# A change to a kernel

A Trainium2 kernel in raw Bass. Each change is traced through the code before it is run; then its result is given, and at the end why.

## The inputs

From the reference program:

~~~python
kernel_name = 'mk_seq_preln_d1_jaxref_r8_e99c20'
~~~

The reference program's inputs, by name, type and shape:

~~~text
L0_attn_hidden_size: float32 [2, 1024, 512]
L0_attn_Wq_c: float32 [192, 512]
L0_attn_bq_c: float32 [192]
L0_attn_Wq_up: float32 [6144, 192]
L0_attn_bq_up: float32 [6144]
L0_attn_Wkv_c: float32 [128, 512]
L0_attn_bkv_c: float32 [128]
L0_attn_Wkv_up: float32 [8192, 64]
L0_attn_bkv_up: float32 [8192]
L0_attn_Wo: float32 [512, 128]
L0_attn_bo: float32 [512]
L0_ffn_k0: bool [512, 512]
L0_ffn_s0: float32 []
L0_ffn_k1: bool [512, 512]
L0_ffn_s1: float32 []
L0_ffn_k2: bool [512, 512]
L0_ffn_s2: float32 []
~~~

## The kernel

This version passes the check below. Parts that the changes do not touch are left out, as marked.

~~~python
from contextlib import ExitStack
from functools import partial
import numpy as np
import concourse.bass as bass
from concourse import mybir
F32 = mybir.dt.float32
F32R = mybir.dt.float32r
F16 = mybir.dt.float16
U8 = mybir.dt.uint8
I32 = mybir.dt.int32
ACT = mybir.ActivationFunctionType
ALU = mybir.AluOpType
AX = mybir.AxisListType
ds = bass.ds
P = 128
NH = 32
NOPE, ROPE, VH = 128, 64, 128
QHEAD = NOPE + ROPE
QL, KVL = 192, 64
QB = QL - P
HID = 512
KT = HID // P
BATCH, SEQ = 2, 1024
TOK = BATCH * SEQ
TT = TOK // P
BLK = 512
NB = TOK // BLK
UN = BLK // P
KEYT = SEQ // P
NG = NB * NH
EPS = 1e-5
SCALE = float(1.0 / np.sqrt(QHEAD))
EXC = round(HID * 0.8)
INH = float(np.float32(-0.8 / (1.0 - 0.8)))
R_WK = QL
R_BK = R_WK + KVL
R_BQ = R_BK + 1
R_QR = R_BQ + 1
R_N = R_QR + 2 * ROPE
HG = 4
LIFT = float(12 * np.log(2.0))
NORM_MAX = 23.0
TINY = 1e-30
def f32(ap):
    return ap.bitcast(F32)
def prepare(nc, dram, keep):
    with ExitStack() as ctx:
        sb = lambda n, s, d=F32: ctx.enter_context(nc.sbuf_tensor(n, s, d))
        ps = lambda n: ctx.enter_context(nc.psum_tensor(n, [P, 512], F32))
        sem = lambda n: ctx.enter_context(nc.semaphore(n))
# ... lines 51 to 94 left out
        W = 66
        B0 = UN * KVL
        REACH, TERM, TOP = 3, 6, 7
# ... lines 98 to 100 left out
        block = ctx.enter_context(nc.Block())
        def turns(eng, head, turn):
            head(0)
            with eng.Fori(0, NB - 1) as n:
                turn(n, n + 1)
            turn(NB - 1, None)
        @block.gpsimd
        def _(pool):
            for free in (emptied, proj_out, latent_low, n_out, split_done, xn_used, xnL_ready, xnL_ready, *split_out):
                pool.sem_inc(free, 1)
            nc.gpsimd.memset(ident[:], 0.0).then_inc(const, 1)
            nc.gpsimd.memset(ones[:], 1.0).then_inc(const, 1)
            nc.gpsimd.memset(eps[:], EPS).then_inc(const, 1)
            nc.gpsimd.memset(scales[:], SCALE).then_inc(const, 1)
            nc.gpsimd.memset(ones_all[:], 1.0).then_inc(const, 1)
            pool.sem_inc(squared, 1)
            pool.wait_ge(const, 5)
            nc.gpsimd.affine_select(out=ident[:], in_=ident[:], compare_op=ALU.not_equal, fill=1.0, base=0,
                                    pattern=[[-1, P]], channel_multiplier=1).then_inc(const, 1)
            pool.wait_ge(wlH_ready, 1)
            pool.wait_ge(xn_ready, UN)
            for j in range(3):
                c = slice(j * P, (j + 1) * P)
                nc.gpsimd.tensor_tensor(wlL[:, :, c], wl[:, :, c], f32(wlH[:, :, c]), ALU.subtract).then_inc(wlL_ready, 1)
            def scale_rope(n, i):
                pool.wait_ge(raw_in[i], 16 * n + 16)
                pool.wait_ge(split_done, 2 * n + i + 1)
                nc.gpsimd.tensor_tensor(full[:, :, :, KVL:P], raw[i][:, :, R_QR:R_N].rearrange("p h (s c) -> p h s c", s=2),
                                        scales[:], ALU.mult).then_inc(rope_done, 1)
            def low_latents(n, which):
                tok = ds(n * BLK, BLK)
                for j in which:
                    src, rows, part = ((kvf, P, "kvT"), (qaf, P, "qa"), (qbf, P, "qb"))[j]
                    pool.wait_ge(proj_out, 3 * n + j + 2)
                    high = keep[part + "H"][0:rows, tok]
                    nc.gpsimd.tensor_tensor(keep[part + "L"][0:rows, tok], src[0:rows, :], high if j == 0 else f32(high),
                                            ALU.subtract).then_inc(latent_low, 1)
            nc.gpsimd.memset(wsum[:], 0.0).then_inc(wsum_clear, 1)
            nc.gpsimd.memset(f32(split[1][:, :, 0, :]), 0.0).then_inc(wsum_clear, 1)
            nc.gpsimd.memset(f32(split[1][0:QB, :, 2, :]), 0.0).then_inc(wsum_clear, 1)
            with pool.Fori(0, NB - 1) as n:
                scale_rope(n, 0)
                low_latents(n, range(3))
                scale_rope(n, 1)
            scale_rope(NB - 1, 0)
            low_latents(NB - 1, (0,))
            scale_rope(NB - 1, 1)
            low_latents(NB - 1, (1, 2))
        @block.sync
        def _(sp):
            def load(g, i):
                sp.dma_start(raw[i][:], dram["raw"][g].rearrange("p (h c) -> p h c", h=HG)).then_inc(raw_in[i], 16)
            def load_x(n):
                sp.wait_ge(x_in, 16 * n)
                sp.dma_start(x_all[:, UN * n:UN * (n + 1), :],
                             dram["x"][n * BLK:(n + 1) * BLK, :].rearrange("(t p) d -> p t d", p=P)).then_inc(x_in, 16)
            def store(g, i):
                sp.dma_start(dram["weff"][g].rearrange("h p c -> p h c"),
                             f32(split[i][:].rearrange("p h t c -> p h (t c)"))).then_inc(split_out[i], 16)
            for half, loaded in enumerate((x_half, x_in)):
                sp.dma_start(x_all[:, 2 * half:2 * half + 2, :],
                             dram["x"][2 * half * P:2 * (half + 1) * P, :].rearrange("(t p) d -> p t d", p=P)).then_inc(loaded, 16)
            sp.dma_start(wl[:], dram["wlT"].rearrange("(k p) c -> p k c", p=P)).then_inc(w_in, 16)
            sp.dma_start(pb[:], dram["pb"]).then_inc(w_in, 16)
            load_x(1)
            load(0, 0)
            load(1, 1)
            sp.dma_start(bqr[P - ROPE:P, :], dram["bqrT"]).then_inc(bias_in, 16)
            load_x(2)
            load_x(3)
            with sp.Fori(0, groups // 2 - 1) as g2:
                for i in range(2):
                    sp.wait_ge(half_done, 4 * g2 + 2 * i + 1)
                    load(2 * g2 + i + 2, i)
                    sp.wait_ge(split_done, 2 * g2 + i + 2)
                    store(2 * g2 + i, i)
            for i in range(2):
                sp.wait_ge(split_done, groups + i)
                store(groups - 2 + i, i)
            for i in range(2):
                sp.wait_ge(split_out[i], 16 * (groups // 2) + 1)
            for i in range(2):
                sp.dma_start(f32(keep["weff"][i][:].rearrange("p t c -> p (t c)")),
                             dram["weff_h"][i]).then_inc(keep["weff_in"][i], 16)
        @block.tensor
        def _(pe):
            mm = nc.tensor.matmul
            def turned(n, tiles):
                for t in tiles:
                    pe.wait_ge(xnL_ready, UN * n + t + 1)
                    pe.wait_ge(xn_ready, UN * n + t + 1)
                    for k in range(KT):
                        last = nc.tensor.transpose(psT[t % 2][:, k * P:(k + 1) * P], xn[:, t, k * P:(k + 1) * P], ident[:])
                    last.then_inc(xn_used, 1)
            def project(n, which):
                if 0 in which:
                    pe.wait_ge(xnL_ready, UN * n + UN + 2)
                    pe.wait_ge(proj_out, 3 * n + 1)
                for j in which:
                    out, c = (psA, psB, psC)[j], slice(j * P, (j + 1) * P)
                    pe.wait_ge(wlL_ready, j + 1)
                    for k in range(KT):
                        mm(out[:], wlH[:, k, c], xnH[:, k, :], start=(k == 0), stop=False)
                        mm(out[:], wlH[:, k, c], xnL[:, k, :], start=False, stop=False)
                        last = mm(out[:], wlL[:, k, c], xnH[:, k, :], start=False, stop=(k == KT - 1))
                    last.then_inc(proj_done, 1)
            def absorb(n, i):
                pe.wait_ge(raw_in[i], 16 * n + 16)
                pe.wait_ge(emptied, 2 * n + i + 1)
                for h in range(HG):
                    right = raw[i][:, h, R_WK:R_WK + W]
                    mm(vA[:, h, :], raw[i][:, h, 0:P], right, start=True, stop=True)
                    last = mm(vB[:, h, :], raw[i][:, h, P:R_BK], right, start=True, stop=True)
                last.then_inc(absorbed, 1)
            def head(n):
                pe.wait_ge(const, 6)
                turned(n, range(UN))
                pe.wait_ge(wabs_ready, 1)
                for k in range(KT):
                    last = mm(psN[:, B0:B0 + 1], wabs[:, k, 0:P], ones[:], start=(k == 0), stop=(k == KT - 1))
                last.then_inc(bound_done, 1)
            def turn_back(n):
                for u in range(UN):
                    last = nc.tensor.transpose(psN[:, u * KVL:(u + 1) * KVL], kvf[0:KVL, u * P:(u + 1) * P], ident[0:KVL, 0:KVL])
                last.then_inc(n_done, 1)
# ... lines 226 to 251 left out
            pe.wait_ge(q_step, 1)
            mm(psA[0:NH, 0:1], bqk[:], ones[:], start=True, stop=True).then_inc(bsum_done, 1)
            banks = (psT[0], psT[1], psE, psF)
            for n in range(NB):
# ... lines 256 to 260 left out
                mm(out, wcBHL[:], keep["qbH"][:, tok], start=False, stop=False)
                mm(out, wcBHL[:], keep["qbL"][:, tok], start=False, stop=True).then_inc(cT_done, 1)
                if n == 1:
                    pe.wait_ge(q_step, REACH)
                    pe.wait_ge(n_out, NB + 1)
                    mm(psN[:, B0 + 1:B0 + 2], ones_all[:], reach[:, 0:1], start=True, stop=True).then_inc(reach_done, 1)
                if n == 2:
                    pe.wait_ge(q_step, TERM)
                    pe.wait_ge(proj_out, 3 * NB)
                    mm(psB[0:1, 0:P], term[:], ident[:], start=True, stop=True).then_inc(term_turned, 1)
            pe.wait_ge(q_step, TOP)
            mm(psN[:, B0 + 2:B0 + 3], ones_all[0:1, :], top[0:1, :], start=True, stop=True).then_inc(top_spread, 1)
            for n in range(NB):
                pe.wait_ge(cT_out, n + 1)
# ... lines 275 to 278 left out
        def _(act):
            def deviation(n):
                act.wait_ge(stats, 2 * UN * n + 2 * UN)
                nc.scalar.activation(std[:], mv[:, :, 1], ACT.Sqrt, bias=eps[:]).then_inc(std_done, 1)
            def read_turned(n, tiles):
                for t in tiles:
                    act.wait_ge(xn_used, UN * n + t + 2)
                    nc.scalar.activation(xnH[:, :, t * P:(t + 1) * P], psT[t % 2][:].rearrange("p (k c) -> p k c", k=KT),
                                         ACT.Copy).then_inc(xnH_ready, 1)
            def read_absorbed(n, i):
                g = 2 * n + i
                act.wait_ge(absorbed, g + 1)
                act.wait_ge(split_done, g + 1)
                heads = ds(g * HG, HG)
                nc.scalar.activation(full[:, :, 0, 0:KVL], vA[:, :, 0:KVL], ACT.Copy, scale=SCALE)
                nc.scalar.activation(full[0:QB, :, 1, 0:KVL], vB[0:QB, :, 0:KVL], ACT.Copy, scale=SCALE)
                nc.scalar.activation(wcA[:, heads], vA[:, :, KVL], ACT.Copy, scale=SCALE)
                nc.scalar.activation(wcB[0:QB, heads], vB[0:QB, :, KVL], ACT.Copy, scale=SCALE)
                nc.scalar.activation(keep["beff"][0:KVL, heads], vB[QB:P, :, KVL + 1], ACT.Copy,
                                     scale=SCALE).then_inc(emptied, 1)
            def head(n):
                act.wait_ge(const, 5)
                nc.scalar.activation(bsum[:], eps[:], ACT.Sqrt)
                deviation(n)
                act.wait_ge(w_in, 32)
                nc.scalar.activation(wlH[:], wl[:], ACT.Copy).then_inc(wlH_ready, 1)
                nc.scalar.activation(wabs[:, :, 0:P], wl[:, :, 0:P], ACT.Abs).then_inc(wabs_ready, 1)
                nc.scalar.activation(pbabs[:], pb[:], ACT.Abs).then_inc(wabs_ready, 1)
                read_turned(n, range(UN))
                nc.scalar.activation(wabs[:, :, P:3 * P], wl[:, :, P:3 * P], ACT.Square).then_inc(wabs_ready, 1)
                act.wait_ge(wsum_clear, 3)
            def squares(g, i):
                act.wait_ge(split_done, g + 2)
                act.wait_ge(squared, 2 * g + 3)
                nc.scalar.activation(junk[0][:], f32(split[i][:, :, 0, :]), ACT.Square,
                                     accum_out=wsum[:, 0, ds(g + 1, 1)]).then_inc(squared, 1)
                nc.scalar.activation(junk[1][0:QB], f32(split[i][0:QB, :, 2, :]), ACT.Square,
                                     accum_out=wsum[0:QB, 1, ds(g + 1, 1)]).then_inc(squared, 1)
            def read_projected(n, which):
                tok = ds(n * BLK, BLK)
                for j in which:
                    out, src, hi = ((kvf, psA, "kvTH"), (qaf, psB, "qaH"), (qbf, psC, "qbH"))[j]
                    act.wait_ge(proj_done, 3 * n + j + 1)
                    if j == 0:
                        act.wait_ge(k_scaled, 1)
                    factor, bias = (scale[:, 0:1], kbias[:, 0:1]) if j == 0 else (1.0, pb[:, j:j + 1])
                    nc.scalar.activation(out[:], src[:], ACT.Identity, bias=bias, scale=factor)
                    nc.scalar.activation(keep[hi][:, tok], src[:], ACT.Identity, bias=bias, scale=factor).then_inc(proj_out, 1)
            def turn(n, nxt):
# ... lines 328 to 339 left out
                else:
# ... lines 341 to 347 left out
                    squares(2 * n + 1, 1)
            turns(act, head, turn)
            act.wait_ge(bsum_done, 1)
            nc.scalar.activation(bsum[0:NH, :], psA[0:NH, 0:1], ACT.Copy).then_inc(bsum_out, 1)
            act.wait_ge(bsum_out, 1)
            act.wait_ge(q_step, 2)
# ... lines 354 to 359 left out
        def _(dve):
            v = nc.vector
            def norm(n):
# ... lines 363 to 377 left out
                for t in range(UN):
                    v.tensor_scalar(xn[:, t, :], rows(t), mv[:, t, 0:1], rstd[:, t:t + 1],
                                    ALU.subtract, ALU.mult).then_inc(xn_ready, 1)
            def low_turned(n, tiles):
                for t in tiles:
                    dve.wait_ge(xnH_ready, UN * n + t + 1)
                    at = (slice(None), slice(None), slice(t * P, (t + 1) * P))
                    v.tensor_tensor(xnL[at], psT[t % 2][:].rearrange("p (k c) -> p k c", k=KT), f32(xnH[at]),
                                    ALU.subtract).then_inc(xnL_ready, 1)
            def split_absorbed(n, i):
                g = 2 * n + i
# ... lines 389 to 399 left out
                dve.wait_ge(half_done, 2 * g + 1)
                v.tensor_tensor(low, full[:, :, 0, :], f32(high), ALU.subtract)
                dve.wait_ge(half_done, 2 * g + 2)
                v.tensor_tensor(split[i][QB:P, :, 2, :], full[0:QB, :, 1, :], f32(split[i][0:QB, :, 2, :]),
                                ALU.subtract).then_inc(split_done, 1)
            def scales_of_latents():
                dve.wait_ge(bound_done, 1)
# ... lines 407 to 423 left out
            def reach_of_queries():
                dve.wait_ge(squared, 2 * groups + 3)
                v.reduce_max(rooted[:, 2:4], wsum[:], AX.X).then_inc(q_step, 1)
                dve.wait_ge(roots_out, 1)
                v.scalar_tensor_tensor(out=bound[:, 1:3], in0=root[:, 0:2], scalar=NORM_MAX, in1=pbabs[:, 1:3],
                                       op0=ALU.mult, op1=ALU.add).then_inc(scale_out, 1)
                dve.wait_ge(scale_out, 3)
                v.tensor_tensor(reach[:, 1:2], root[:, 3:4], bound[:, 2:3], ALU.mult).then_inc(scale_out, 1)
                dve.wait_ge(scale_out, 4)
                v.scalar_tensor_tensor(out=reach[:, 0:1], in0=root[:, 2:3], scalar=bound[:, 1:2], in1=reach[:, 1:2],
                                       op0=ALU.mult, op1=ALU.add).then_inc(q_step, 1)
            def scale_of_queries():
                dve.wait_ge(bias_in, 16)
                v.tensor_scalar(keep["beff"][KVL:P, :], bqr[KVL:P, :], SCALE, None, ALU.mult).then_inc(q_step, 1)
                dve.wait_ge(q_step, 4)
                v.reduce_max(btop[:], keep["beff"][:], AX.X, apply_absolute_value=True).then_inc(q_step, 1)
                dve.wait_ge(q_step, 5)
                dve.wait_ge(reach_done, 1)
# ... lines 442 to 458 left out
            def head(n):
                norm(n)
                low_turned(n, range(UN))
                scales_of_latents()
            def turn(n, nxt):
# ... lines 464 to 471 left out
                if nxt is None:
# ... lines 473 to 477 left out
                    dve.wait_ge(wc_high, 2)
                    v.tensor_tensor(wcAL[:], wcA[:], f32(wcAH[:]), ALU.subtract)
                    v.tensor_tensor(wcBHL[QB:P, :], wcB[0:QB, :], f32(wcBHL[0:QB, :]), ALU.subtract).then_inc(wc_ready, 1)
                dve.wait_ge(n_done, n + 1)
                four = psN[:, 0:UN * KVL].rearrange("p (u c) -> p u c", u=UN)
                kvn = keep["kvn"][:, ds(UN * n, UN), :]
                v.tensor_copy(kvn[:, :, 0:KVL], four).then_inc(n_high, 1)
                dve.wait_ge(n_high, n + 1)
                v.tensor_tensor(kvn[:, :, KVL:P], four, kvn[:, :, 0:KVL], ALU.subtract).then_inc(n_out, 1)
            turns(dve, head, turn)
            reach_of_queries()
            scale_of_queries()
            dve.wait_ge(c_done, 1)
            v.tensor_copy(keep["c_all"][:].rearrange("p (n h u) -> p n u h", n=NB, h=NH),
                          psA[:].rearrange("p (n u h) -> p n u h", n=NB, h=NH)).then_inc(c_ready, 1)
            dve.wait_ge(c_ready, 1)
            v.scalar_tensor_tensor(out=keep["c_lift"][:], in0=keep["c_all"][:], scalar=LIFT, in1=keep["c_all"][:],
                                   op0=ALU.add, op1=ALU.subtract)
SLOTS = 3
def attention(nc, dram, keep):
    with ExitStack() as ctx:
        sb = lambda n, s, d=F32: ctx.enter_context(nc.sbuf_tensor(n, s, d))
        sem = lambda n: ctx.enter_context(nc.semaphore(n))
        weff, weff_in = keep["weff"], keep["weff_in"]
        wv = [sb(f"wv{i}", [P, VH]) for i in range(2)]
        wvH, wvL = keep["wvH"], keep["wvL"]
        qef = [sb(f"qef{i}", [P, BLK]) for i in range(2)]
        qeH = [sb(f"qeH{i}", [P, BLK], F16) for i in range(3)]
        qeL = [sb(f"qeL{i}", [P, BLK], F16) for i in range(3)]
        halves = [sb(f"halves{i}", [P, 2, SEQ], F16) for i in range(UN)]
        PT = [sb(f"PT{i}", [P, 2 * KEYT, BLK], F16) for i in range(2)]
        prob0 = sb("prob0", [P, SEQ])
        wvs = sb("wv_scaled", [KVL, VH])
        onorm, onormH, onormL = (keep[n] for n in ("onorm", "onormH", "onormL"))
        row = [sb(f"recip_row{i}", [P, BLK]) for i in range(2)]
        mx, shift, rs, recip = (sb(n, [P, 2 * UN]) for n in ("mx", "shift", "rs", "recip"))
        row1, one2, sized = sb("row1", [P, KT, 2]), sb("one2", [P, 2]), sb("sized", [P, 2])
        bv, ones = sb("bv", [NH, VH]), sb("ones_row", [NH, BLK])
        unit = sb("unit_tile", [P, VH])
        S = ctx.enter_context(nc.psum_tensor("S", [P, SLOTS, SEQ], F32))
        O = ctx.enter_context(nc.psum_tensor("O", [P, BLK], F32))
        V = ctx.enter_context(nc.psum_tensor("V", [P, BLK], F32))
        wv_in = [sem(f"wv_in{i}") for i in range(2)]
        turned = [sem(f"turned{i}") for i in range(UN)]
        weff_next = [sem(f"weff_next{i}") for i in range(2)]
        names = ("bv_in", "ones_set", "scores_ready", "max_ready", "shift_ready", "probs_ready",
                 "high_out", "low_out", "low0_out", "recip_ready", "row_filled", "pv_done", "onorm_ready", "wv_done", "vsum_out",
                 "wv_split", "onorm_high", "onorm_low", "ffn_in", "row_ready", "bo_added", "projected0", "summed0",
                 "stats0", "std0_done", "rstd0_done", "sign_ready", "q_filled", "q_high", "q_copied", "q_low", "row_out")
        (bv_in, ones_set, scores_ready, max_ready, shift_ready, probs_ready, high_out, low_out, low0_out,
         recip_ready, row_filled, pv_done, onorm_ready, wv_done, vsum_out,
         wv_split, onorm_high, onorm_low, ffn_in, row_ready, bo_added, projected0, summed0,
         stats0, std0_done, rstd0_done, sign_ready, q_filled, q_high, q_copied, q_low, row_out) = (sem(n) for n in names)
        ident = keep["ident"]
        projection = [V[:]] * (UN - 1) + [S[:, 0, 0:BLK]]
        block = ctx.enter_context(nc.Block())
        def steps(eng, body, after=2):
            for g in range(NG):
                body(g, g // NH, g % NH, g % 2)
            for g in range(NG, NG + after):
                body(g, NB, g - NG, g % 2)
        def exists(g):
            return 0 <= g < NG
        def lows(t):
            return (UN - 1) * (t // UN) + t % UN
        def turns(g, par):
            return g // 2 + 1
        @block.sync
        def _(sp):
            sp.dma_start(bv[:], dram["bv"]).then_inc(bv_in, 16)
            sp.dma_start(keep["x0"][:], dram["x"][0:BLK, :].rearrange("(t p) d -> p t d", p=P)).then_inc(ffn_in, 16)
            sp.dma_start(keep["wo"][:], dram["woT"]).then_inc(ffn_in, 16)
            sp.dma_start(keep["bo"][:], dram["bo"].partition_broadcast(P)).then_inc(ffn_in, 16)
            for j in range(3):
                sp.dma_start(keep["flags"][:, j], dram[f"k{j}"].rearrange("(k p) n -> p k n", p=P)).then_inc(ffn_in, 16)
                sp.dma_start(keep["sc"][:, j:j + 1], dram[f"s{j}"].partition_broadcast(P)).then_inc(ffn_in, 16)
            def turn(g, u, par):
                if u:
                    sp.wait_ge(low_out, lows(UN * g + u))
                else:
                    sp.wait_ge(low0_out, g + 1)
                sp.dma_start(PT[par][:, :, u * P:(u + 1) * P], halves[u][:].rearrange("p t s -> p (t s)"),
                             transpose=True).then_inc(turned[u], 16)
            def body(g, b, h, par):
                if exists(g):
                    if g >= 2:
                        sp.wait_ge(pv_done, g - 1)
                    for u in range(UN):
                        turn(g, u, par)
            steps(sp, body, after=0)
        @block.gpsimd
        def _(pool):
            copied = sem("wv_copied")
            nc.gpsimd.memset(ones[:], 1.0).then_inc(ones_set, 1)
            nc.gpsimd.memset(unit[:], 1.0).then_inc(ones_set, 1)
            pool.wait_ge(ones_set, 2)
            nc.gpsimd.tensor_scalar(unit[:], unit[:], keep["inv"][:], None, ALU.mult).then_inc(ones_set, 1)
            pool.wait_ge(ones_set, 3)
            row, row2 = keep["row"], keep["row2"]
            def rows():
                nc.gpsimd.memset(keep["eps4"][:], EPS)
                nc.gpsimd.memset(row[:], 1.0).then_inc(row_ready, 1)
                pool.wait_ge(row_ready, 1)
                nc.gpsimd.affine_select(out=row[:], in_=row[:], compare_op=ALU.is_ge, fill=INH, base=EXC - 1,
                                        pattern=[[-P, KT]], channel_multiplier=-1).then_inc(row_ready, 1)
                pool.wait_ge(row_ready, 2)
                nc.gpsimd.tensor_scalar(row2[:, :, 0], row[:], 2.0, None, ALU.mult).then_inc(row_ready, 1)
                nc.gpsimd.tensor_scalar(row2[:, :, 1], row[:], -1.0, None, ALU.mult).then_inc(row_ready, 1)
            def signed_rows():
                pool.wait_ge(sign_ready, 2)
                pool.wait_ge(row_ready, 4)
                nc.gpsimd.tensor_scalar(row1[:], row2[:], keep["sign"][:, 1:2], None, ALU.mult).then_inc(row_ready, 1)
                pool.wait_ge(row_ready, 5)
                nc.gpsimd.tensor_scalar(row1[:], row1[:], 2.0 ** -8, None, ALU.mult).then_inc(row_ready, 1)
                nc.gpsimd.tensor_scalar(one2[:, 0:1], keep["sign"][:, 0:1], 2.0, None, ALU.mult).then_inc(row_ready, 1)
                nc.gpsimd.tensor_scalar(one2[:, 1:2], keep["sign"][:, 0:1], -1.0, None, ALU.mult).then_inc(row_ready, 1)
            def weights(j, k):
                pool.wait_ge(row_ready, 8)
                twice, minus = ((one2[:, 0:1], one2[:, 1:2]), (row1[:, k, 0:1], row1[:, k, 1:2]),
                                (row2[:, k, 0:1], row2[:, k, 1:2]))[j]
                nc.gpsimd.tensor_scalar(keep[f"w{j}"][:, k, :], keep["flags"][:, j, k, :], twice, minus, ALU.mult, ALU.add)
            def biased(t):
                nc.gpsimd.tensor_tensor(keep["x0"][:, t, :], keep["x0"][:, t, :], keep["bo"][:], ALU.add).then_inc(bo_added, 1)
            ahead = {20 + t: partial(biased, t) for t in range(UN)} | {28: rows, 36: signed_rows}
            ahead |= {40 + 2 * (KT * j + k): partial(weights, j, k) for j in range(3) for k in range(KT)}
            def split_q(k):
                pool.wait_ge(q_copied, k + 1)
                nc.gpsimd.tensor_copy(qeH[k % 3][:], qef[k % 2][:]).then_inc(q_high, 1)
                pool.wait_ge(q_high, k + 1)
                nc.gpsimd.tensor_tensor(qeL[k % 3][:], qef[k % 2][:], qeH[k % 3][:], ALU.subtract).then_inc(q_low, 1)
            def load_weights(k):
                pool.wait_ge(q_filled, k - 1)
                pool.dma_start(f32(weff[k % 2][:].rearrange("p t c -> p (t c)")),
                               dram["weff_h"][k % NH]).then_inc(weff_next[k % 2], 16)
            load_weights(2)
            split_q(0)
            split_q(1)
            def body(g, b, h, par):
                if exists(g - 2) and exists(g - 1):
                    pool.wait_ge(onorm_ready, g - 1)
                    if g >= 3:
                        pool.wait_ge(wv_done, g - 2)
                    nc.gpsimd.tensor_copy(onormH[:], onorm[:]).then_inc(onorm_high, 1)
                    pool.wait_ge(onorm_high, g - 1)
                    nc.gpsimd.tensor_tensor(onormL[:], onorm[0:KVL, :], f32(onormH[0:KVL, :]), ALU.subtract).then_inc(onorm_low, 1)
                if exists(g):
                    pool.wait_ge(high_out, UN * g + 1)
                    nc.gpsimd.tensor_tensor(halves[0][:, 1, :], prob0[:], halves[0][:, 0, :], ALU.subtract).then_inc(low0_out, 1)
                    if g >= 2:
                        pool.wait_ge(wv_split, g - 1)
                    pool.dma_start(wv[par][:], dram["wv"][h]).then_inc(wv_in[par], 16)
                if exists(g + 3):
                    load_weights(g + 3)
                if exists(g - 1):
                    i = 1 - par
                    if g >= 3:
                        pool.wait_ge(wv_done, g - 2)
                    pool.wait_ge(wv_in[i], 16 * turns(g - 1, i))
                    nc.gpsimd.tensor_tensor(wvH[i][:], wv[i][:], unit[:], ALU.mult).then_inc(copied, 1)
                    nc.gpsimd.tensor_tensor(wvs[:], wv[i][0:KVL, :], unit[0:KVL, :], ALU.mult).then_inc(copied, 1)
                    pool.wait_ge(copied, 2 * g)
                    nc.gpsimd.tensor_tensor(wvL[i][:], wvs[:], f32(wvH[i][0:KVL, :]), ALU.subtract).then_inc(wv_split, 1)
                if exists(g + 2):
                    split_q(g + 2)
                if g in ahead:
                    pool.wait_ge(ffn_in, 16 * 9)
                    ahead[g]()
            steps(pool, body)
        @block.tensor
        def _(pe):
            mm = nc.tensor.matmul
            def project_queries(nxt):
# ... lines 650 to 655 left out
                w = weff[i]
                mm(O[:], w[:, 0, :], keep["qaH"][:, tok], start=True, stop=False)
                mm(O[:], w[:, 0, :], keep["qaL"][:, tok], start=False, stop=False)
                mm(O[:], w[:, 1, :], keep["qaH"][:, tok], start=False, stop=False)
                mm(O[:], w[:, 2, :], keep["qbH"][:, tok], start=False, stop=False)
                mm(O[:], w[:, 2, :], keep["qbL"][:, tok], start=False, stop=True).then_inc(q_filled, 1)
            project_queries(0)
            for _ in range(8):
                mm(S[:, SLOTS - 1, 0:BLK], keep["kvTH"][:, 0:P], keep["kvTH"][:, 0:BLK], start=True, stop=True)
            pe.wait_ge(q_copied, 1)
            project_queries(1)
            def body(g, b, h, par):
                on = exists(g)
                batch = (g - 2) // NH // 2
                def scores(u):
                    t = UN * g + u
                    if u == 0:
                        pe.wait_ge(q_low, g + 1)
                    if t >= SLOTS and (t - SLOTS) % UN:
                        pe.wait_ge(low_out, lows(t - SLOTS))
                    elif t >= SLOTS:
                        pe.wait_ge(probs_ready, t - SLOTS + 1)
                    q = slice(u * P, (u + 1) * P)
                    for c in range(2):
                        keys = slice((b // 2) * SEQ + c * BLK, (b // 2) * SEQ + (c + 1) * BLK)
                        out = S[:, t % SLOTS, c * BLK:(c + 1) * BLK]
                        mm(out, qeH[g % 3][:, q], keep["kvTH"][:, keys], start=True, stop=False)
                        mm(out, qeH[g % 3][:, q], keep["kvTL"][:, keys], start=False, stop=False)
                        last = mm(out, qeL[g % 3][:, q], keep["kvTH"][:, keys], start=False, stop=True)
                    last.then_inc(scores_ready, 1)
                def values():
                    pe.wait_ge(row_out, g - 1)
                    if not on:
                        pe.wait_ge(onorm_ready, g - 2)
                    for u in range(UN):
                        pe.wait_ge(turned[u], 16 * (g - 1))
                    for kt in range(KEYT):
                        mm(O[:], keep["kvn"][:, batch * KEYT + kt, :], PT[par][:, kt, :], start=(kt == 0), stop=False)
                    for kt in range(KEYT):
                        half = slice(kt % 2 * KVL, (kt % 2 + 1) * KVL)
                        last = mm(O[half, :], keep["kvn"][:, batch * KEYT + kt, 0:KVL], PT[par][:, KEYT + kt, :],
                                  start=False, stop=(kt >= KEYT - 2))
                    last.then_inc(pv_done, 1)
                def output():
                    pe.wait_ge(wv_split, g - 1)
                    pe.wait_ge(onorm_high, g - 1)
                    pe.wait_ge(onorm_low, g - 1)
                    mm(V[:], wvH[par][:], onormH[:], start=False, stop=False)
                    mm(V[:], wvH[par][0:KVL, :], onormL[:], start=False, stop=False)
                    mm(V[:], wvL[par][:], onormH[0:KVL, :], start=False, stop=h == (1 if on else 0)).then_inc(wv_done, 1)
                def project_tile(t):
                    mm(projection[t], keep["vsum"][:, t * P:(t + 1) * P], keep["wo"][:], start=True,
                       stop=True).then_inc(projected0, 1)
                def repeat_row(k, out):
                    pe.wait_ge(recip_ready, k + 1)
                    for u in range(UN):
                        at = k % 2 * UN + u
                        last = nc.tensor.transpose(out[:, u * P:(u + 1) * P], recip[:, at:at + 1].broadcast_to((P, P)), ident[:])
                    last.then_inc(row_filled, 1)
# ... lines 715 to 724 left out
                if g == NG:
                    pe.wait_ge(low_out, lows(UN * NG - 2))
                    project_tile(UN - 1)
                if exists(g - 2):
# ... lines 729 to 731 left out
                if on:
# ... lines 733 to 744 left out
                    if h == 2:
                        if b:
                            pe.wait_ge(summed0, b)
                        else:
                            pe.wait_ge(bv_in, 16)
                            pe.wait_ge(ones_set, 1)
                        mm(V[:], bv[:], ones[:], start=True, stop=False)
                if exists(g - 2) and exists(g - 1):
                    output()
            steps(pe, body)
        @block.scalar
        def _(act):
            def copy_q(nxt):
                h, i = nxt % NH, nxt % 2
                act.wait_ge(q_filled, nxt + 1)
                if nxt >= 2:
                    act.wait_ge(q_low, nxt - 1)
                bias, factor = keep["beff"][:, h:h + 1], keep["qscale"][:, 0:1]
                nc.scalar.activation(qef[i][:], O[:], ACT.Identity, bias=bias, scale=factor).then_inc(q_copied, 1)
            nc.scalar.activation(rs[:, 0:1], keep["unscale"][:], ACT.Exp)
            copy_q(0)
            copy_q(1)
            def body(g, b, h, par):
                def probabilities(u):
                    return prob0[:] if u == 0 else S[:, (UN * g + u) % SLOTS, :]
                def exp(u):
                    t, col = UN * g + u, par * UN + u
                    act.wait_ge(shift_ready, t + 1)
                    if g and u == 0:
                        act.wait_ge(low0_out, g)
                    nc.scalar.activation(probabilities(u), S[:, t % SLOTS, :], ACT.Exp, bias=shift[:, col:col + 1],
                                         scale=keep["unscale"][:, 0:1],
                                         accum_out=rs[:, col:col + 1]).then_inc(probs_ready, 1)
                def high(u):
                    t = UN * g + u
                    act.wait_ge(probs_ready, t + 1)
                    if g:
                        act.wait_ge(turned[u], 16 * g)
                    nc.scalar.activation(halves[u][:, 0, :], probabilities(u), ACT.Copy).then_inc(high_out, 1)
                def copy_row(out):
                    act.wait_ge(row_filled, g)
                    if g >= 3:
                        act.wait_ge(onorm_ready, g - 2)
                    nc.scalar.activation(row[1 - par][:], out, ACT.Copy).then_inc(row_out, 1)
                if exists(g):
                    for u in range(UN):
                        if u == 3 and exists(g + 2):
                            copy_q(g + 2)
                        exp(u)
                        if u == 3 and exists(g - 1):
                            copy_row(O[:])
                        high(u)
                if g == NG:
                    copy_row(S[:, 2, 0:BLK])
                    act.wait_ge(row_ready, 1)
                    act.wait_ge(stats0, 2 * UN)
                    nc.scalar.activation(keep["std0"][:], keep["mv0"][:, :, 1], ACT.Sqrt,
                                         bias=keep["eps4"][:]).then_inc(std0_done, 1)
            steps(act, body)
        @block.vector
        def _(dve):
            v = nc.vector
            def low(t):
                u = t % UN
                dve.wait_ge(high_out, t + 1)
                v.tensor_tensor(halves[u][:, 1, :], S[:, t % SLOTS, :], halves[u][:, 0, :], ALU.subtract).then_inc(low_out, 1)
            def body(g, b, h, par):
                on, one = exists(g), exists(g - 1)
                def maximum(u):
                    col, t = par * UN + u, UN * g + u
                    dve.wait_ge(scores_ready, t + 1)
                    v.reduce_max(mx[:, col:col + 1], S[:, t % SLOTS, :], AX.X, negate=True).then_inc(max_ready, 1)
                def shifted(u):
                    col = par * UN + u
                    at = slice(g * UN + u, g * UN + u + 1)
                    dve.wait_ge(max_ready, 4 * g + u + 1)
                    v.tensor_scalar(shift[:, col:col + 1], mx[:, col:col + 1], keep["unscale"][:, 0:1],
                                    keep["c_lift"][:, at], ALU.mult, ALU.add).then_inc(shift_ready, 1)
                def add_projection(t):
                    dve.wait_ge(bo_added, t + 1)
                    dve.wait_ge(projected0, t + 1)
                    v.tensor_tensor(keep["x0"][:, t, :], projection[t], keep["x0"][:, t, :], ALU.add).then_inc(summed0, 1)
                def statistics(t):
                    dve.wait_ge(summed0, t + 1)
                    v.bn_stats(keep["st0"][:, t, :], keep["x0"][:, t, :]).then_inc(stats0, 1)
# ... lines 830 to 842 left out
                def reciprocals():
                    dve.wait_ge(probs_ready, UN * g)
                    if g >= 3:
                        dve.wait_ge(row_filled, g - 2)
                    v.reciprocal(recip[:, (1 - par) * UN:(2 - par) * UN],
                                 rs[:, (1 - par) * UN:(2 - par) * UN]).then_inc(recip_ready, 1)
                def normalized():
                    dve.wait_ge(pv_done, g - 1)
                    dve.wait_ge(row_out, g - 1)
                    if g >= 3:
                        dve.wait_ge(onorm_low, g - 2)
                    v.tensor_tensor(onorm[:], O[:], row[par][:], ALU.mult).then_inc(onorm_ready, 1)
                if on:
                    for u in range(UN):
# ... lines 857 to 884 left out
                if g == NG:
# ... lines 886 to 888 left out
                    for t in range(UN):
                        v.tensor_scalar(keep["xn2"][:, t, :], keep["x0"][:, t, :], keep["mv0"][:, t, 0:1],
                                        keep["rstd0"][:, t:t + 1], ALU.subtract, ALU.mult)
                if g == NG + 1:
                    normalized()
# ... lines 894 to 896 left out
def feed_forward(nc, dram, keep):
    with ExitStack() as ctx:
        sb = lambda n, s, d=F32: ctx.enter_context(nc.sbuf_tensor(n, s, d))
        ps = lambda n: ctx.enter_context(nc.psum_tensor(n, [P, 512], F32))
        sem = lambda n: ctx.enter_context(nc.semaphore(n))
# ... lines 902 to 907 left out
        st, mv, std, rstd = sb("st4", [P, UN, 6]), sb("mv4", [P, UN, 2]), sb("std4", [P, UN]), sb("rstd4", [P, UN])
        aH = [sb(f"aH{i}", [P, KT, BLK], F16) for i in range(3)]
        aL = [sb(f"aL{i}", [P, KT, BLK], F16) for i in range(3)]
        L = [ps(f"L{i}") for i in range(4)]
        C = [ps(f"C{i}") for i in range(4)]
        x_in = [sem(f"x1_in{n}") for n in range(NB)]
        stored = [sem(f"stored{i}") for i in range(2)]
        names = ("projected", "turned", "layers_done", "last_high", "x_bo", "summed", "stats", "std4_done", "rstd4_done",
                 "normed", "high_in", "split_in", "relu_done", "split_h", "y_done", "last_ready", "last_low",
                 "last_out", "last_added")
        (projected, turned, layers_done, last_high, x_bo, summed, stats, std_done, rstd_done, normed, high_in, split_in,
         relu_done, split_h, y_done, last_ready, last_low, last_out, last_added) = (sem(n) for n in names)
        ident = keep["ident"]
        block = ctx.enter_context(nc.Block())
        def tokens(n, t):
            return x0[:, t, :] if n == 0 else x1[:, UN * (n - 1) + t, :]
        @block.sync
        def _(sp):
            for n in range(1, NB):
                sp.dma_start(x1[:, UN * (n - 1):UN * n, :],
                             dram["x"][n * BLK:(n + 1) * BLK, :].rearrange("(t p) d -> p t d", p=P)).then_inc(x_in[n], 16)
            for n in range(NB - 1):
                sp.wait_ge(y_done, UN * n + UN)
                sp.dma_start(dram["out"][n * BLK:(n + 1) * BLK, :].rearrange("(t p) d -> p t d", p=P),
                             y[n % 2][:]).then_inc(stored[n % 2], 16)
            for t in range(UN):
                sp.wait_ge(y_done, UN * (NB - 1) + t + 1)
                sp.dma_start(dram["out"][(UN * (NB - 1) + t) * P:(UN * (NB - 1) + t + 1) * P, :],
                             y[(NB - 1) % 2][:, t, :]).then_inc(stored[1], 16)
            sp.wait_ge(stored[0], 16 * 2)
            sp.wait_ge(stored[1], 16 * (1 + UN))
        @block.gpsimd
        def _(pool):
            nc.gpsimd.tensor_copy(onormH[:], onorm[:]).then_inc(last_high, 1)
            pool.wait_ge(last_high, 1)
            nc.gpsimd.tensor_tensor(onormL[:], onorm[0:KVL, :], f32(onormH[0:KVL, :]), ALU.subtract).then_inc(last_low, 1)
            for n in range(1, NB):
                pool.wait_ge(x_in[n], 16)
                if n > 1:
                    pool.wait_ge(normed, UN * (n - 1))
                for t in range(UN):
                    nc.gpsimd.tensor_tensor(tokens(n, t), tokens(n, t), bo[:], ALU.add).then_inc(x_bo, 1)
        @block.tensor
        def _(pe):
            mm = nc.tensor.matmul
            def last_output():
                pe.wait_ge(split_in, KT)
                pe.wait_ge(last_high, 1)
                pe.wait_ge(last_low, 1)
                mm(C[UN - 1][:], wvH[:], onormH[:], start=True, stop=False)
                mm(C[UN - 1][:], wvH[0:KVL, :], onormL[:], start=False, stop=False)
                mm(C[UN - 1][:], wvL[:], onormH[0:KVL, :], start=False, stop=True).then_inc(last_out, 1)
            def project(n):
                for t in range(UN):
                    if n == 1 and t == UN - 1:
                        pe.wait_ge(last_added, 1)
                    pe.wait_ge(split_in, KT * n)
                    tok = slice(n * BLK + t * P, n * BLK + (t + 1) * P)
                    mm(C[t][:], vsum[:, tok], wo[:], start=True, stop=True).then_inc(projected, 1)
            def turn(n):
                if n:
                    pe.wait_ge(summed, UN * n)
                    pe.wait_ge(normed, UN * n)
                for k in range(KT):
                    for t in range(UN):
                        last = nc.tensor.transpose(C[k][:, t * P:(t + 1) * P], xn2[:, t, k * P:(k + 1) * P], ident[:])
                    last.then_inc(turned, 1)
            def hidden(n, layer, ready, base):
                for m in range(KT):
                    cols = slice(m * P, (m + 1) * P)
                    if layer == 0 and n:
                        pe.wait_ge(y_done, UN * (n - 1) + m + 1)
                    for k in range(KT):
                        if m == 0:
                            pe.wait_ge(ready, base + k + 1)
                        mm(L[m][:], w[layer][:, k, cols], aH[layer][:, k, :], start=(k == 0), stop=False)
                        last = mm(L[m][:], w[layer][:, k, cols], aL[layer][:, k, :], start=False, stop=(k == KT - 1))
                    last.then_inc(layers_done, 1)
            def output(n):
                for t in range(UN):
                    tok = slice(t * P, (t + 1) * P)
                    for k in range(KT):
                        if t == 0:
                            pe.wait_ge(split_h, 2 * KT * n + KT + k + 1)
                        mm(L[t][:], aH[2][:, k, tok], w[2][:, k, :], start=(k == 0), stop=False)
                        last = mm(L[t][:], aL[2][:, k, tok], w[2][:, k, :], start=False, stop=(k == KT - 1))
                    last.then_inc(layers_done, 1)
            turn(0)
            for n in range(NB):
                hidden(n, 0, split_in, KT * n)
                if n == 0:
                    last_output()
                if n + 1 < NB:
                    project(n + 1)
                hidden(n, 1, split_h, 2 * KT * n)
                if n + 1 < NB:
                    turn(n + 1)
                output(n)
        @block.scalar
        def _(act):
            def deviation(n):
                act.wait_ge(stats, 2 * UN * n)
                nc.scalar.activation(std[:], mv[:, :, 1], ACT.Sqrt, bias=eps[:]).then_inc(std_done, 1)
            def high(n):
                for k in range(KT):
                    act.wait_ge(turned, KT * n + k + 1)
                    if n:
                        act.wait_ge(layers_done, 3 * KT * (n - 1) + KT)
                    nc.scalar.activation(aH[0][:, k, :], C[k][:], ACT.Copy).then_inc(high_in, 1)
            def relu(n, layer):
                for m in range(KT):
                    act.wait_ge(layers_done, 3 * KT * n + layer * KT + m + 1)
                    nc.scalar.activation(aH[layer + 1][:, m, :], L[m][:], ACT.Relu).then_inc(relu_done, 1)
            high(0)
            for n in range(NB):
                relu(n, 0)
                if n + 1 < NB:
                    deviation(n + 1)
                relu(n, 1)
                if n + 1 < NB:
                    high(n + 1)
        @block.vector
        def _(dve):
            v = nc.vector
            def norm(n):
                for t in range(UN):
                    dve.wait_ge(x_bo, UN * (n - 1) + t + 1)
                    dve.wait_ge(projected, UN * (n - 1) + t + 1)
                    v.tensor_tensor(tokens(n, t), C[t][:], tokens(n, t), ALU.add).then_inc(summed, 1)
                for t in range(UN):
                    dve.wait_ge(summed, UN * (n - 1) + t + 1)
                    v.bn_stats(st[:, t, :], tokens(n, t)).then_inc(stats, 1)
                for t in range(UN):
                    dve.wait_ge(stats, 2 * UN * (n - 1) + t + 1)
                    v.bn_aggr(mv[:, t, :], st[:, t, :]).then_inc(stats, 1)
                dve.wait_ge(std_done, n)
                v.reciprocal(rstd[:], std[:]).then_inc(rstd_done, 1)
                dve.wait_ge(rstd_done, n)
                for t in range(UN):
                    v.tensor_scalar(xn2[:, t, :], tokens(n, t), mv[:, t, 0:1], rstd[:, t:t + 1],
                                    ALU.subtract, ALU.mult).then_inc(normed, 1)
            def low(n):
                for k in range(KT):
                    dve.wait_ge(high_in, KT * n + k + 1)
                    v.tensor_tensor(aL[0][:, k, :], C[k][:], aH[0][:, k, :], ALU.subtract).then_inc(split_in, 1)
            def split(n, layer):
                for m in range(KT):
                    dve.wait_ge(relu_done, 2 * KT * n + layer * KT + m + 1)
                    v.scalar_tensor_tensor(out=aL[layer + 1][:, m, :], in0=L[m][:], scalar=0.0, in1=aH[layer + 1][:, m, :],
                                           op0=ALU.max, op1=ALU.subtract).then_inc(split_h, 1)
            low(0)
            for n in range(NB):
                split(n, 0)
                if n == 0:
                    last = vsum[:, (NB - 1) * BLK:NB * BLK]
                    dve.wait_ge(last_out, 1)
                    v.tensor_tensor(last, C[UN - 1][:], last, ALU.add).then_inc(last_added, 1)
                if n + 1 < NB:
                    norm(n + 1)
                split(n, 1)
                if n + 1 < NB:
                    low(n + 1)
                if n > 1:
                    dve.wait_ge(stored[n % 2], 16)
                for t in range(UN):
                    dve.wait_ge(layers_done, 3 * KT * n + 2 * KT + t + 1)
                    v.scalar_tensor_tensor(out=y[n % 2][:, t, :], in0=L[t][:], scalar=factor[:, 0:1], in1=tokens(n, t),
                                           op0=ALU.mult, op1=ALU.add).then_inc(y_done, 1)
def layer(nc, dram):
    with ExitStack() as ctx:
        sb = lambda n, s, d=F32: ctx.enter_context(nc.sbuf_tensor(n, s, d))
        keep = {
# ... lines 1080 to 1084 left out
            "weff_in": [ctx.enter_context(nc.semaphore(f"weff_in{i}")) for i in range(2)],
# ... lines 1086 to 1127 left out
def kernel(**inputs):
# ... lines 1129 to 1132 left out
    dram = {n: nc.dram_tensor("in_" + n, v.shape, mybir.dt.from_np(v.dtype), kind="ExternalInput").ap()
            for n, v in arrays.items()}
    dram["out"] = nc.dram_tensor("out", (TOK, HID), F32, kind="ExternalOutput").ap()
    dram["weff"] = nc.dram_tensor("weff_scratch", (NH // HG, HG, P, 3 * P), F32, kind="Internal").ap()
# ... lines 1137 to 1141 left out
~~~

## The check

Each version is built for the chip and then run in the instruction-level simulator with its race detector on. The run must end, and the outputs must be finite and agree with the reference within bounds. A version can fail by a data race, a semaphore race, a deadlock, NaN or inf, wrong values, a read of memory that it has not written, or a refusal by the build. The simulator fills memory that was never written with NaN and refuses most reads of bytes that still belong to an earlier tile.

## Change 1, to the kernel above

~~~diff
--- before.py
+++ after.py
@@ -494,6 +494,7 @@
             v.scalar_tensor_tensor(out=keep["c_lift"][:], in0=keep["c_all"][:], scalar=LIFT, in1=keep["c_all"][:],
                                    op0=ALU.add, op1=ALU.subtract)
 SLOTS = 3
+HB = 7
 def attention(nc, dram, keep):
     with ExitStack() as ctx:
         sb = lambda n, s, d=F32: ctx.enter_context(nc.sbuf_tensor(n, s, d))
@@ -504,7 +505,7 @@
         qef = [sb(f"qef{i}", [P, BLK]) for i in range(2)]
         qeH = [sb(f"qeH{i}", [P, BLK], F16) for i in range(3)]
         qeL = [sb(f"qeL{i}", [P, BLK], F16) for i in range(3)]
-        halves = [sb(f"halves{i}", [P, 2, SEQ], F16) for i in range(UN)]
+        halves = [sb(f"halves{i}", [P, 2, SEQ], F16) for i in range(HB)]
         PT = [sb(f"PT{i}", [P, 2 * KEYT, BLK], F16) for i in range(2)]
         prob0 = sb("prob0", [P, SEQ])
         wvs = sb("wv_scaled", [KVL, VH])
@@ -518,7 +519,7 @@
         O = ctx.enter_context(nc.psum_tensor("O", [P, BLK], F32))
         V = ctx.enter_context(nc.psum_tensor("V", [P, BLK], F32))
         wv_in = [sem(f"wv_in{i}") for i in range(2)]
-        turned = [sem(f"turned{i}") for i in range(UN)]
+        turned = [sem(f"turned{i}") for i in range(2 * UN)]
         weff_next = [sem(f"weff_next{i}") for i in range(2)]
         names = ("bv_in", "ones_set", "scores_ready", "max_ready", "shift_ready", "probs_ready",
                  "high_out", "low_out", "low0_out", "recip_ready", "row_filled", "pv_done", "onorm_ready", "wv_done", "vsum_out",
@@ -556,8 +557,8 @@
                     sp.wait_ge(low_out, lows(UN * g + u))
                 else:
                     sp.wait_ge(low0_out, g + 1)
-                sp.dma_start(PT[par][:, :, u * P:(u + 1) * P], halves[u][:].rearrange("p t s -> p (t s)"),
-                             transpose=True).then_inc(turned[u], 16)
+                sp.dma_start(PT[par][:, :, u * P:(u + 1) * P], halves[(UN * g + u) % HB][:].rearrange("p t s -> p (t s)"),
+                             transpose=True).then_inc(turned[par * UN + u], 16)
             def body(g, b, h, par):
                 if exists(g):
                     if g >= 2:
@@ -622,7 +623,8 @@
                     nc.gpsimd.tensor_tensor(onormL[:], onorm[0:KVL, :], f32(onormH[0:KVL, :]), ALU.subtract).then_inc(onorm_low, 1)
                 if exists(g):
                     pool.wait_ge(high_out, UN * g + 1)
-                    nc.gpsimd.tensor_tensor(halves[0][:, 1, :], prob0[:], halves[0][:, 0, :], ALU.subtract).then_inc(low0_out, 1)
+                    own = halves[UN * g % HB]
+                    nc.gpsimd.tensor_tensor(own[:, 1, :], prob0[:], own[:, 0, :], ALU.subtract).then_inc(low0_out, 1)
                     if g >= 2:
                         pool.wait_ge(wv_split, g - 1)
                     pool.dma_start(wv[par][:], dram["wv"][h]).then_inc(wv_in[par], 16)
@@ -688,7 +690,7 @@
                     if not on:
                         pe.wait_ge(onorm_ready, g - 2)
                     for u in range(UN):
-                        pe.wait_ge(turned[u], 16 * (g - 1))
+                        pe.wait_ge(turned[par * UN + u], 16 * turns(g - 2, par))
                     for kt in range(KEYT):
                         mm(O[:], keep["kvn"][:, batch * KEYT + kt, :], PT[par][:, kt, :], start=(kt == 0), stop=False)
                     for kt in range(KEYT):
@@ -778,9 +780,9 @@
                 def high(u):
                     t = UN * g + u
                     act.wait_ge(probs_ready, t + 1)
-                    if g:
-                        act.wait_ge(turned[u], 16 * g)
-                    nc.scalar.activation(halves[u][:, 0, :], probabilities(u), ACT.Copy).then_inc(high_out, 1)
+                    if t >= HB:
+                        act.wait_ge(turned[(t - HB) % (2 * UN)], 16 * ((t - HB) // (2 * UN) + 1))
+                    nc.scalar.activation(halves[t % HB][:, 0, :], probabilities(u), ACT.Copy).then_inc(high_out, 1)
                 def copy_row(out):
                     act.wait_ge(row_filled, g)
                     if g >= 3:
@@ -805,9 +807,8 @@
         def _(dve):
             v = nc.vector
             def low(t):
-                u = t % UN
                 dve.wait_ge(high_out, t + 1)
-                v.tensor_tensor(halves[u][:, 1, :], S[:, t % SLOTS, :], halves[u][:, 0, :], ALU.subtract).then_inc(low_out, 1)
+                v.tensor_tensor(halves[t % HB][:, 1, :], S[:, t % SLOTS, :], halves[t % HB][:, 0, :], ALU.subtract).then_inc(low_out, 1)
             def body(g, b, h, par):
                 on, one = exists(g), exists(g - 1)
                 def maximum(u):
~~~

### Trace

1. The diff, hunk by hunk.
 - `HB = 7` is a new module constant.
 - `halves` grows from 4 to 7 tiles of `[P, 2, SEQ]` F16, 4096 B per partition each.
 - `turned` grows from 4 to 8 semaphores.
 - SP `turn`: the source becomes `halves[(UN * g + u) % HB]`, the increment goes to `turned[par * UN + u]`.
 - Pool: the low part of tile 0 uses `own = halves[UN * g % HB]`.
 - PE `values`: the wait becomes `turned[par * UN + u] >= 16 * turns(g - 2, par)`.
 - ACT `high`: slot `t % HB`, and the wait names tile `t - HB`.
 - DVE `low`: slot `t % HB`; the local `u` goes.

2. Do all four engines name the same slot for one tile? With t = 4g + u, SP uses (4g+u) % 7, ACT t % 7, DVE t % 7, and Pool `UN * g % HB`, which Python reads as (4g) % 7. For g = 2: Pool 8 % 7 = 1, ACT t = 8 gives 1, SP gives 1. For t = 511 SP, ACT and DVE give 0. They agree.

3. Does each DMA count land on the semaphore that is waited on? par * 4 + u equals t % 8, since par = g % 2. The k-th use of a semaphore is t // 8 + 1. ACT waits for tile t - 7 with `turned[(t - HB) % (2 * UN)]` and `16 * ((t - HB) // (2 * UN) + 1)`.
 - t = 0..6: no wait, and each slot is in its first use.
 - t = 7: turned[0] >= 16, tile 0, slot 0.
 - t = 8: turned[1] >= 16, tile 1, slot 1.
 - t = 15: turned[0] >= 32, tile 8, slot 1 (15 % 7 = 1, 8 % 7 = 1).
 - t = 511: tile 504, turned[0] >= 16 * 64, slot 0.
 The full 16 per transfer is asked for, and the Trainium skill's DMA page says that only then has all data landed.

4. PE side. At step g, `values` consumes head g - 2. `turns(g - 2, par)` is (g - 2) // 2 + 1. For g = 2: turned[0..3] >= 16, tiles 0..3. For g = 3: turned[4..7] >= 16, tiles 4..7. For g = 129: 127 // 2 + 1 = 64, turned[4..7] >= 1024, tiles 508..511. Each semaphore receives 512 / 8 = 64 transfers, so 1024 is reached and not exceeded.

5. Can two transfers on one semaphore be in flight together and fill each other's count? Tile t + 8 shares with t. Its issue needs `high(t + 8)`, which on ACT follows `high(t + 7)`, and that one waited for tile t to be complete. So tile t is complete before t + 8 is issued. With four semaphores and seven slots, t and t + 4 could have overlapped on one semaphore; the eight semaphores exclude that.

6. Can a wait be met while a later increment is under way? ACT at t waits on tile t - 7; the next increment there is from t + 1. SP issues t + 1 only after `low_out` or `low0_out`, both behind `high_out` >= t + 2, which ACT gives after the wait at t. PE at step g: the next increment is from the transfers of head g, and SP holds these at `sp.wait_ge(pv_done, g - 1)`, given by the same `values` call. No ambiguity.

7. Overwrite of the first half of a slot: `high(t)` writes slot t % 7, whose last readers are the transfer of t - 7 and the `low` (DVE or Pool) of t - 7. The transfer is waited for directly; the low part precedes it through `low_out` or `low0_out`. The second half is written after `high_out` >= t + 1, so it lies behind the same wait. Pool's write at g = 2 (tile 8, slot 1) follows `high_out` >= 9, hence turned[1] >= 16.

8. What did the removed wait order besides `halves`? The old wait let ACT pass tile t only after the transfer of t - 4. That carried `pv_done`, `low_out` and `low0_out` facts.
 - PT: SP itself waits on `pv_done`, so the destination is still protected.
 - `prob0`: `exp` for u = 0 keeps `act.wait_ge(low0_out, g)`. This also keeps the Pool ordering of step g - 1.
 - S slots: `scores` waits on `low_out` or `probs_ready` for t - 3. In-place exp and `low` are ordered by shift_ready and high_out.
 - `row`: `copy_row` waits `onorm_ready >= g - 2`, which is `normalized` of step g - 1, the last reader of that buffer.

9. More buffers that the lag might expose.
 - `qef`: `copy_q` waits `q_low >= nxt - 1`.
 - `qeH[(g+2) % 3]` was read by the scores of head g - 1. Pool at step g passed `high_out >= 4g + 1`, which needs the scores of tile 4g; PE's matmuls complete in program order, after head g - 1.
 - `rs`: `exp` at g rewrites the columns read by `reciprocals` in step g - 1. `exp` waits `shift_ready >= 4g + u + 1`, incremented by a DVE instruction of body g, later on a strict FIFO engine. The exact place of the call is left out, but every call in body g - 1 precedes body g.
 - `shift`: its rewrite at t needs scores t, hence exp t - 3, beyond exp t - 8.
 - `recip`: guarded by `row_filled`.
 None leans on the removed wait.

10. Deadlock? ACT now waits for tile t - 7 instead of t - 4, an earlier transfer in SP's order. PE waits for the same transfers as before under other counts. Since every new wait asks for no more than an old one, no new cycle arises.

11. Transposes: all are issued from SP, so they remain one stream. The source is still 2-byte, 128 partitions, 2048 contiguous elements into SBUF, and each tile is 4096 B, so alignment holds.

12. Space. Growth is 3 * 4096 = 12288 B per partition. The printed attention tiles: wv 1024, qef 4096, qeH and qeL 6144, halves 28672, PT 32768, prob0 4096, wvs 512, row 4096, small ones 176, bv 512, ones 2048, unit 512: 84656 B. `keep` is left out (`layer`), so the total cannot be formed. From the shapes in use (kvT, qa, qb, kvn, weff, vsum, x0, flags, w, xn2 and others) about 106 to 120 KB is plausible, below the about 208 KiB available with room, but not proven.

13. Semaphores: 8 + 2 + 2 + 32 + `copied` is 45 in this block, plus the kept ones, below the 256 on the core, of which some are reserved. After the block, the last transfers 508..511 are waited for by PE at step 129, so later reuse of this SBUF is safe. No hidden line was edited; a hidden use of `turned` or `halves` cannot be excluded but nothing printed shows one.

14. Weighing. No fault found. The riskiest new access is `high(t)` writing `halves[t % HB]` while transfers lag, closed by `act.wait_ge(turned[(t - HB) % (2 * UN)], 16 * ((t - HB) // (2 * UN) + 1))`. The remaining doubt is the space held by `keep`. The version is expected to pass.

Verdict before the run: it passes the check (chance of passing: 87 in 100).

### Result

The version passed the check. It also gave the right result on a Trainium2 chip.

## Why change 1 passed

A near version failed with a semaphore race:

~~~text
SemaphoreRace: Activation (I-13818) waits for semaphore $155 turned0 >= 16, which can be met by SP (I-1025) (incremented it to 16) and also by SP (I-1033) (incremented it to 32): on hardware the wait may pass after either.
~~~

From that version to this one:

~~~diff
--- before.py
+++ after.py
@@ -520,5 +520,5 @@
         V = ctx.enter_context(nc.psum_tensor("V", [P, BLK], F32))
         wv_in = [sem(f"wv_in{i}") for i in range(2)]
-        turned = [sem(f"turned{i}") for i in range(UN)]
+        turned = [sem(f"turned{i}") for i in range(2 * UN)]
         weff_next = [sem(f"weff_next{i}") for i in range(2)]
         names = ("bv_in", "ones_set", "scores_ready", "max_ready", "shift_ready", "probs_ready",
@@ -559,5 +559,5 @@
                     sp.wait_ge(low0_out, g + 1)
                 sp.dma_start(PT[par][:, :, u * P:(u + 1) * P], halves[(UN * g + u) % HB][:].rearrange("p t s -> p (t s)"),
-                             transpose=True).then_inc(turned[u], 16)
+                             transpose=True).then_inc(turned[par * UN + u], 16)
             def body(g, b, h, par):
                 if exists(g):
@@ -691,5 +691,5 @@
                         pe.wait_ge(onorm_ready, g - 2)
                     for u in range(UN):
-                        pe.wait_ge(turned[u], 16 * (g - 1))
+                        pe.wait_ge(turned[par * UN + u], 16 * turns(g - 2, par))
                     for kt in range(KEYT):
                         mm(O[:], keep["kvn"][:, batch * KEYT + kt, :], PT[par][:, kt, :], start=(kt == 0), stop=False)
@@ -782,5 +782,5 @@
                     act.wait_ge(probs_ready, t + 1)
                     if t >= HB:
-                        act.wait_ge(turned[(t - HB) % UN], 16 * ((t - HB) // UN + 1))
+                        act.wait_ge(turned[(t - HB) % (2 * UN)], 16 * ((t - HB) // (2 * UN) + 1))
                     nc.scalar.activation(halves[t % HB][:, 0, :], probabilities(u), ACT.Copy).then_inc(high_out, 1)
                 def copy_row(out):
~~~

The easiest break is the deeper slot ring. With `HB = 7`, ACT's `high` waits only for the transfer of tile t - 7, so the transfers of tiles t and t + 4 may both be in flight.

In the near version both incremented `turned[u]`. ACT's wait before tile 7, `turned[(t - HB) % UN]` with 16, was meant for tile 0. The message says `turned0 >= 16` can be met by SP I-1025 or by SP I-1033; these are likely the transfers of tiles 0 and 4. The skill page on DMA gives the chip's side: when two DMAs in flight share a semaphore, their partial increments can fill one another's count, so the wait can pass before the first has landed.

`turned[par * UN + u]` makes the index t % 8. The next transfer on that semaphore is tile t + 8. It needs `high(t + 8)`, which stands on ACT behind `high(t + 7)`, and that waited for all of tile t. The two can therefore never overlap. PE asks for `16 * turns(g - 2, par)`, the matching count.

The original kernel had four semaphores but was safe: `act.wait_ge(turned[u], 16 * g)` finished tile t - 4 before `high(t)`, so the increments on one semaphore were ordered.

The trace in hindsight. The forecast was right. Step 5 decided it: it names the overlap of t and t + 4 on one semaphore under four semaphores and shows that eight exclude it. Step 3 recounts correctly: tile 7 asks turned[0] for 16, tile 15 for 32, tile 511 for 1024. Step 6 correctly places the next increment for ACT at tile t + 1 and for PE at head g. The 84656 B and the 45 semaphores also recount. Step 12's figure for `keep` was a guess over left-out lines; the result settles that the kernel fits. Step 9's view of `reciprocals` and `shifted`, and step 13's view of hidden uses, rested on calls not printed; the passing run shows no fault there.

To carry over. When a buffer ring behind DMAs is deepened, check that, where a wait counts a completion semaphore's previous transfer but not its next one, the next is issued only after a wait for the full count of the previous one; here seven slots over four semaphores broke that and eight semaphores restored it.
